# A change to a kernel

A Trainium2 kernel in raw Bass. Each change is traced through the code before it is run; then its result is given, and at the end why.

## The inputs

The reference program's inputs, by name, type and shape:

~~~text
x: float32 [8, 2048, 128]
adj: int32 [8, 2048, 2048]
L0_gnn_W1: float32 [8, 128, 32]
L0_gnn_a1: float32 [8, 64]
L0_gnn_W2: float32 [256, 128]
L0_gnn_a2: float32 [256]
L1_gnn_W_self: float32 [128, 128]
L1_gnn_b_self: float32 [128]
L1_gnn_W_neigh: float32 [128, 128]
L1_gnn_b_neigh: float32 [128]
L1_gnn_gamma: float32 [128]
L1_gnn_beta: float32 [128]
L2_gnn_W: float32 [128, 128]
L2_gnn_a: float32 [64, 1]
L3_gnn_W: float32 [128, 128]
L3_gnn_B: float32 [128, 128]
~~~

## The kernel

This version passes the check below. Parts that the changes do not touch are left out, as marked.

~~~python
from contextlib import ExitStack
import concourse.bass as bass
from concourse import mybir
ALU = mybir.AluOpType
ACT = mybir.ActivationFunctionType
AX = mybir.AxisListType.X
F8 = mybir.dt.float8e4
F32, BF16, F16 = mybir.dt.float32, mybir.dt.bfloat16, mybir.dt.float16
U8, I8, U32, I32 = mybir.dt.uint8, mybir.dt.int8, mybir.dt.uint32, mybir.dt.int32
P = 128
EPS = 1e-5
SLOPE = 0.2
# ... lines 13 to 15 left out
ONE8 = 56
# ... lines 17 to 27 left out
def build(nc, x, adj, W1, a1, W2, a2, Wself, bself, Wneigh, bneigh, gamma, beta, WC, aC, W3, B3, out):
    B, N, F = x.shape
    T = N // P
    LA = Layer("gat_heads", W1.shape[0], W1.shape[2], 1)
# ... lines 32 to 34 left out
    KW = N + KEYS
    SP3 = 3 * F + 2
    ROUNDS = B * T * N // KEYS
    SHARE = 2 * T // LA.H
# ... lines 39 to 45 left out
    with ExitStack() as ctx:
        def sb(name, shape, dt=F32):
            return ctx.enter_context(nc.sbuf_tensor(name, shape, dt))
        def sem(name):
            return ctx.enter_context(nc.semaphore(name))
        A = sb("A", [P, T, N], U8)
        AT = sb("AT", [P, T, N], U8)
# ... lines 53 to 64 left out
        Pbuf = sb("Pbuf", [P, 2, N])
        Rb = sb("Rb", [P, 2, N])
        hT = sb("hT", [P, 2, 2, P])
        iota = sb("iota", [P, N], F16)
# ... lines 69 to 72 left out
        before = sb("before", [T, T + 1])
        selfidx = sb("selfidx", [P, T])
        tmpi = sb("tmpi", [P, T], I32)
# ... lines 76 to 80 left out
        for L in (LA, LB, LC):
            Wf[L] = dict(cat=sb(L.name + "_cat", [P, L.KB, L.H * L.D + 2 * L.H]),
                         f1=sb(L.name + "_f1", [P, L.KB, L.H]), f2=sb(L.name + "_f2", [P, L.KB, L.H]))
        Wsn = sb("Wsn", [P, 2, F])
        W3s = sb("W3s", [P, 2, F])
        rowsb = sb("rowsb", [P, 4, F])
        deg = sb("deg", [P, T])
        lone = sb("lone", [P, T])
        lone_before = sb("lone_before", [P, T])
        selfkey = sb("selfkey", [P, T])
        aii = sb("aii", [P, T])
        small = sb("small", [P, 5, T])
        pooled = sb("pooled", [P, 2, F])
        count = sb("count", [P, 2, 1])
        stats = sb("stats", [P, T, 6])
        f2c = sb("f2c", [P, T, 16])
        Rc = sb("Rc", [P, T, 8])
        q = sb("q", [P, T, 8])
        d = sb("d", [P, T, 8])
        hsum = sb("hsum", [P, LA.H * LA.C])
        hpart = sb("hpart", [P, LA.H * LA.C])
        cmax = sb("cmax", [8, 1])
        cdiag = sb("cdiag", [8, 8])
        rden = sb("rden", [P, T])
        mdeg = sb("mdeg", [T, 2])
        mdegi = sb("mdegi", [T, 2], I32)
        cumf = sb("cumf", [1, T + 1])
        cum = sb("cum", [1, B * (T + 1)], I32)
# ... lines 109 to 115 stand in the diff
        stage_bf = Pbuf[:, 0, :].bitcast(BF16).rearrange("p (u n) -> p u n", u=2)
        PS3 = WHbuf[:, 0:T * SP3 // 2].bitcast(BF16).rearrange("p (t c) -> p t c", t=T)
        A8 = AT[:, :, :].bitcast(F8)
        Y = xcbuf[:, 0:T * F].rearrange("p (t f) -> p t f", t=T)
        Pflat = Pbuf[:, :, :].rearrange("p u n -> p (u n)")
        rest = Pbuf[:, 0, :].rearrange("p (t f) -> p t f", t=T)
        tiles_P = [Pbuf[:, 0, :], Pbuf[:, 1, :]]
        free_P = {LA: 2 * T, LB: 2, LC: 2 * T}
        marks = [half[:, k * (N // 4):(k + 1) * (N // 4)].bitcast(I32)
                 for half in (Hn2[:, :, :].rearrange("p t f -> p (t f)"), Pbuf[:, 0, :]) for k in range(4)]
        V = {L: [buffer[:, :, :].rearrange("p t f -> p (t f)").bitcast(BF16)[:, 0:T * 2 * L.G].rearrange("p (t x) -> p t x", t=T)
                 for buffer in pair] for L, pair in ((LA, (X2, Hn)), (LC, (X, Hn)))}
        def WH(L):
            at = T * LB.C if L is LC else 0
            return WHbuf[:, at:at + T * L.H * L.C].rearrange("p (t h c) -> p t h c", t=T, h=L.H)
        ps = ctx.enter_context(nc.psum_tensor("ps", [P, 8, 512], F32))
        psb = ps[:, :, :].rearrange("p b c -> p (b c)").bitcast(BF16).rearrange("p (b c) -> p b c", b=4)
        table = nc.dram_tensor("table", [N + 1, F], F32, kind="Internal").ap()
# ... lines 134 to 139 stand in the diff
        rrows = nc.dram_tensor("rrows", [3, 8, N], F32, kind="Internal").ap()
        w_in = sem("w_in")
        w_fold = sem("w_fold")
        cchain = sem("cchain")
        consts = sem("consts")
        ready = sem("ready")
        settled = sem("settled")
        zero_in = sem("zero_in")
        x_in = sem("x_in")
        x1_out = sem("x1_out")
        bytes_out = sem("bytes_out")
        x1_in = sem("x1_in")
        A_in = sem("A_in")
        h0_out = sem("h0_out")
        h0_in = sem("h0_in")
# ... lines 155 to 160 stand in the diff
        dg_done = sem("dg_done")
        deg_ps = sem("deg_ps")
        cum_ps = sem("cum_ps")
        lv = sem("lv")
        ln = [dict(root=sem(f"ln{k}_root"), st=sem(f"ln{k}_stats"), v=sem(f"ln{k}_chain"), h=sem(f"ln{k}_done")) for k in range(5)]
        S = {L: {k: sem(f"{L.name}_{k}") for k in (
            "T",
            "hT",
            "W",
            "ev",
            "row",
            "v",
            "hs",
            "hsc",
            "cb",
            "exp",
            "rst",
            "rin0", "rin1",
            "p",
            "pe",
            "sg",
            "sv",
            "sa",
            "e",
            "pv",
        )} for L in (LA, LB, LC)}
        tab_in = sem("tab_in")
        keyed = sem("keyed")
# ... lines 189 to 197 left out
        M = {m: {k: sem(f"{m}_{k}") for k in ("T", "hT", "W", "ev", "y")} for m in ("sage", "pool")}
# ... lines 199 to 211 left out
        def plain(eng):
            eng.wait_ge(ready, 1)
        def settle(eng):
            eng.sem_inc(settled, 1)
# ... lines 216 to 225 left out
        def pipeline(eng, load, heads_of, beside, middle, last_layer):
# ... lines 227 to 229 left out
            if B > 1:
                load(1, False)
                heads_of(1, False)
            if B > 2:
                with eng.Fori(0, B - 2) as b:
# ... lines 235 to 238 left out
            if B > 1:
                beside(B - 1, B - 2)
                middle(B - 2, False)
                last_layer(B - 2, None, False)
            beside(None, B - 1)
            middle(B - 1, True)
            last_layer(B - 1, None, True)
        block = ctx.enter_context(nc.Block())
        @block.sync
        def _(sp):
# ... lines 249 to 260 left out
            for dst, src in loads:
                sp.dma_start(dst, src).then_inc(w_in, 16)
# ... lines 263 to 265 left out
            def of(array, n):
                return array[bass.ds(n, 1)].rearrange("o p c -> (o p) c")
            def tile_of(buffer, t):
                return buffer[:, bass.ds(t, 1), :].rearrange("p o c -> p (o c)")
            def flat(buffer):
                return buffer[:, :, :].rearrange("p t f -> p (t f)")
            def exponentials(L, li, b):
                s = S[L]
                plain(sp)
                sp.wait_ge(s["exp"], b * EXPS[L] + 1)
                sp.dma_start(rrows[li, 0:L.H, :], f1row[0:L.H, :]).then_inc(s["rst"], 16)
                plain(sp)
                sp.wait_ge(s["rst"], b * 16 + 16)
                settle(sp)
            def head_rows(L, li, b, h, u):
                s = S[L]
                plain(sp)
                sp.wait_ge(s["sg"], (b * L.H + h) * T + T)
                settle(sp)
                src = rrows[li, bass.ds(h, 1), :].rearrange("o n -> (o n)")
                sp.dma_start(Rb[:, u, :], src.partition_broadcast(P)).then_inc(s[f"rin{u}"], 16)
            def store_lists(b, t):
                lo = sp.value_load(cum[0:1, bass.ds(b * (T + 1) + t, 1)], min_val=0, max_val=ROUNDS)
                hi = sp.value_load(cum[0:1, bass.ds(b * (T + 1) + t + 1, 1)], min_val=0, max_val=ROUNDS)
                with sp.Fori(lo, hi) as r:
                    plain(sp)
                    sp.wait_ge(idx_ready, r + 1)
                    sp.dma_start(lists[bass.ds(r, 1)].rearrange("o p k -> (o p) k"), found_idx[:, :]).then_inc(list_in, 16)
            def head_lists(lists_of, pair, u):
                graph, start, count = lists_of
                for k in range(count // 2) if u == 0 else range(count // 2, count):
                    store_lists(graph, pair * count + (start + k))
            def load(b, alone):
                with sp.Fori(0, T // 2) as tt:
# ... lines 300 to 309 stand in the diff
                sp.dma_start(h0, flat(Hn)).then_inc(h0_out, 16)
                exponentials(LA, 0, b)
                plain(sp)
                sp.wait_ge(cast_done, b * T + (T + 2))
                sp.wait_ge(at_done, b * T + (T + 2))
                settle(sp)
                for u in range(2):
                    head_rows(LA, 0, b, u, u)
                plain(sp)
                sp.wait_ge(lv, b * LV_CHAIN + LV_CHAIN)
                settle(sp)
                def spill(hh):
                    for k in range(SHARE):
                        sp.dma_start(of(bytes_A, b * T + hh * SHARE + k), tile_of(A, hh * SHARE + k)).then_inc(bytes_out, 16)
                        sp.dma_start(of(bytes_AT, b * T + hh * SHARE + k), tile_of(AT, hh * SHARE + k)).then_inc(bytes_out, 16)
                lists_of = (b, *(LIST_ALL if alone else LIST_LA))
                with sp.Fori(0, LA.H // 2 - 1) as hh:
                    for u in range(2):
                        head_lists(lists_of, hh, u)
                        head_rows(LA, 0, b, hh * 2 + (u + 2), u)
                    spill(hh)
                for u in range(2):
                    head_lists(lists_of, LA.H // 2 - 1, u)
                spill(LA.H // 2 - 1)
                plain(sp)
                sp.wait_ge(S[LA]["pe"], b * (LA.H * T) + LA.H * T + free_P[LA])
                sp.wait_ge(h0_out, b * 16 + 16)
                settle(sp)
                sp.dma_start(flat(Hn), h0).then_inc(h0_in, 16)
                if not alone:
                    restore(b, b)
            def beside(b, other):
                if b is None:
                    restore(other + 1, other)
                    return
                exponentials(LB, 1, b)
                sp.dma_start(Rb[:, 0, :], rrows[1, 0, :].partition_broadcast(P)).then_inc(S[LB]["rin0"], 16)
                if other is not None:
                    store_lists(b, LIST_LB)
                plain(sp)
                sp.wait_ge(ln[1]["h"], b * T + T)
                sp.dma_start(of(h1, b), flat(Hn)).then_inc(x1_out, 16)
                sp.dma_start(of(x1, b), flat(X)).then_inc(x1_out, 16)
                if other is not None:
                    plain(sp)
                    sp.wait_ge(maxima, b)
                    settle(sp)
                sp.dma_start(table[1:N + 1, :].rearrange("(t p) f -> p t f", p=P), Hn[:, :, :]).then_inc(tab_in, 16)
                plain(sp)
                sp.wait_ge(tab_in, b * 16 + 16)
                sp.wait_ge(x1_out, b * 32 + 32)
                sp.wait_ge(bytes_out, b * (2 * T * 16) + 2 * T * 16)
                settle(sp)
            def restore(after, latest):
                plain(sp)
                sp.wait_ge(out_done, after * 16)
                sp.wait_ge(S[LA]["pe"], latest * (LA.H * T) + LA.H * T + free_P[LA])
                settle(sp)
                sp.dma_start(flat(Hn2), of(h1, after - 1)).then_inc(x1_in, 16)
                sp.dma_start(flat(X2), of(x1, after - 1)).then_inc(x1_in, 16)
            def middle(b, alone):
                with sp.Fori(0, T) as t:
                    sp.dma_start(tile_of(AT, t), of(bytes_AT, b * T + t)).then_inc(AT_in, 16)
                exponentials(LC, 2, b)
                for u in range(2):
                    head_rows(LC, 2, b, u, u)
                for pair in range(LC.H // 2):
                    for u in range(2):
                        if not alone:
                            head_lists((b + 1, *LIST_LC), pair, u)
                        if pair < LC.H // 2 - 1:
                            head_rows(LC, 2, b, pair * 2 + u + 2, u)
                plain(sp)
                sp.wait_ge(S[LC]["pe"], b * (LC.H * T) + LC.H * T + free_P[LC])
                settle(sp)
                with sp.Fori(0, T) as t:
                    sp.dma_start(tile_of(AT, t), of(bytes_A, b * T + t)).then_inc(A_in, 16)
            def last_layer(b, following, alone):
                if following is not None:
                    plain(sp)
                    sp.wait_ge(S[LC]["pe"], b * (LC.H * T) + LC.H * T + free_P[LC])
                    settle(sp)
                    load(following, False)
                plain(sp)
                sp.wait_ge(x_done, b + 1)
                sp.dma_start(out[bass.ds(b, 1)].rearrange("o (t p) f -> p (o t) f", p=P), X2[:, :, :]).then_inc(out_done, 16)
            sp.sem_inc(out_done, 16)
            pipeline(sp, load, heads_of, beside, middle, last_layer)
            sp.wait_ge(out_done, B * 16 + 16)
        @block.gpsimd
        def _(pool):
            built = [0]
            def c(ins):
                built[0] += 1
                ins.then_inc(cchain, 1)
                pool.wait_ge(cchain, built[0])
            c(pool.memset(ones[:, :], 1.0))
            c(pool.memset(shiftq[:, :], GQ))
            c(pool.memset(shiftd[:, :], GD))
            c(pool.memset(eps[:, :], EPS))
            c(pool.memset(zero_row[:, :], 0.0))
            c(pool.memset(base[:, :], 0.0))
            c(pool.affine_select(out=ident[:, :], in_=ones[:, :], compare_op=ALU.is_equal, fill=0.0, base=0,
                                 pattern=[[-1, P]], channel_multiplier=1))
            c(pool.affine_select(out=before[:, :], in_=ones[0:T, 0:T + 1], compare_op=ALU.is_gt, fill=0.0, base=0,
                                 pattern=[[1, T + 1]], channel_multiplier=-1))
            c(pool.tensor_copy(identb[:, :], ident[:, :]))
            c(pool.affine_select(out=offdiag[:, :], in_=ones[:, :], compare_op=ALU.not_equal, fill=0.0, base=0,
                                 pattern=[[-1, P]], channel_multiplier=1))
            numbers = Rb[:, 0, :].bitcast(I32)
            c(pool.iota(numbers, [[1, N]], base=1, channel_multiplier=0))
# ... lines 421 to 423 left out
            def greater(v, a, b):
                v(pool.tensor_tensor(b, b, a, ALU.subtract))
                settle(pool)
                v(pool.tensor_scalar(b, b, 3.0e38, 0.0, ALU.min, ALU.max))
                v(pool.tensor_tensor(a, a, b, ALU.add))
            def fetch(r, slot):
                plain(pool)
                pool.wait_ge(list_in, r * 16 + 32)
                pool.dma_start(idx[:, slot, :], lists[bass.ds(r, 1)].rearrange("o p k -> (o p) k")).then_inc(idx_in[slot], 16)
            def rows_of(fetched, slot, dst):
                plain(pool)
                pool.wait_ge(idx_in[slot], fetched * 16)
                settle(pool)
# ... lines 437 to 440 left out
            def number(b, t):
                return pool.value_load(cum[0:1, bass.ds(b * (T + 1) + t, 1)], min_val=0, max_val=ROUNDS)
            def tile(b, t, last):
# ... lines 444 to 447 left out
                    plain(pool)
                    pool.wait_ge(idx_in[1], lo * 16 + 16)
                pool.sem_inc(merged, MERGE)
                with pool.Fori(lo + 1, hi) as r:
                    if last:
                        fetch(r, 1)
                    rows_of(r + 1 if last else r, 1, G)
                    v = Chain(pool, merged, r * MERGE, MERGE)
                    for half in range(2):
                        plain(pool)
                        for k in range(half * KEYS // 2, (half + 1) * KEYS // 2):
                            pool.wait_ge(got[k], r * 16 + 16)
                        if half == 1 and not last:
                            fetch(r + 1, 1)
                        part = slice(half * KEYS // 2, (half + 1) * KEYS // 2)
                        greater(v, best[:, part, :], G[:, part, :])
                    v.end()
                    settle(pool)
                if not last:
                    fetch(hi, 0)
                v = Chain(pool, tree, (b * T + t) * TREE, TREE)
                for width in (4, 2, 1):
                    greater(v, best[:, 0:width, :], best[:, width:2 * width, :])
                settle(pool)
                v(pool.tensor_copy(Agg[:, bass.ds(t, 1), :].rearrange("p o f -> p (o f)"), best[:, 0, :]))
                v.end()
                if not last:
# ... lines 475 to 495 stand in the diff
                plain(act)
                act.wait_ge(ln[k]["v"], b * LN_CHAIN + 5)
                act.activation(small[:, 4, :], small[:, 4, :], ACT.Sqrt, bias=eps[:, 0:1], scale=1.0 / F).then_inc(ln[k]["root"], 1)
                plain(act)
                act.wait_ge(ln[k]["v"], (b + 1) * LN_CHAIN)
                with act.Fori(0, T) as t:
                    act.activation(dst[:, bass.ds(t, 1), :], src[:, bass.ds(t, 1), :], func,
                                   bias=small[:, 1, bass.ds(t, 1)], scale=small[:, 0, bass.ds(t, 1)]).then_inc(ln[k]["h"], 1)
            def prepare(L, b):
                s = S[L]
                with act.Fori(0, T // 2) as tt:
                    for u in range(2):
                        n = b * T + tt * 2 + u
                        plain(act)
                        act.wait_ge(s["T"], n + 1)
                        act.wait_ge(s["W"], n + 1)
                        act.activation(hT[:, u, 0:L.KB, :], ps[:, u, 0:L.KB * P].rearrange("p (k c) -> p k c", k=L.KB),
                                       ACT.Copy).then_inc(s["hT"], 1)
                    for u in range(2):
                        n = b * T + tt * 2 + u
                        plain(act)
                        act.wait_ge(s["W"], n + 3)
                        for k, row in enumerate((f1row, f2row)):
                            act.activation(row[0:L.H, bass.ds(tt * (2 * P) + u * P, P)],
                                           ps[0:L.H, 4 + u, k * P:(k + 1) * P], ACT.Copy).then_inc(s["row"], 1)
                plain(act)
                act.wait_ge(s["v"], b * PREP_CHAIN[L] + 4)
                act.activation(f1row[0:L.H, :], f2row[0:L.H, :], ACT.Exp, bias=shiftq[0:L.H, 0:1], scale=1.0).then_inc(s["exp"], 1)
                plain(act)
                act.wait_ge(s["v"], b * PREP_CHAIN[L] + 7)
                act.activation(q[:, :, 0:L.H], f2c[:, :, 0:L.H], ACT.Exp, bias=shiftq[:, 0:1], scale=1 - SLOPE).then_inc(s["exp"], 1)
                act.activation(d[:, :, 0:L.H], f2c[:, :, 0:L.H], ACT.Exp, bias=shiftd[:, 0:1], scale=SLOPE).then_inc(s["exp"], 1)
                if L is not LB:
                    plain(act)
                    act.wait_ge(s["v"], b * PREP_CHAIN[L] + 9)
                    act.activation(Rc[:, :, 0:L.H], f2c[:, :, L.H:2 * L.H], ACT.Exp, bias=shiftq[:, 0:1], scale=1.0).then_inc(s["exp"], 1)
                plain(act)
                act.wait_ge(s["hs"], b + 1)
                act.activation(hsum[:, 0:L.H * L.C], ps[:, 6, 0:L.H * L.C], ACT.Copy).then_inc(s["hsc"], 1)
            def elu_exp(L, n, h):
                plain(act)
                act.wait_ge(S[L]["pv"], n * POST[L] + MINNED[L] + 2 * POST[L])
                E = xc[:, :, h * L.D:(h + 1) * L.D] if L is LA and isinstance(h, int) else \
                    xc[:, :, bass.ds(h * L.D, L.D)] if L is LA else xcbuf[:, T * F:2 * T * F]
                act.activation(E, E, ACT.Exp).then_inc(S[L]["e"], 1)
            def rounded(L, m, u, k):
# ... lines 542 to 547 left out
                act.activation(v, Zs.rearrange("p (t g c) -> p t g c", t=T, g=2), ACT.Copy).then_inc(s["sa"], 1)
            def signs(L, b, h, u, following, ended):
                s, n = S[L], b * L.H + h
                hs = slice(h, h + 1) if isinstance(h, int) else bass.ds(h, 1)
                plain(act)
                act.wait_ge(s[f"rin{u}"], b * (L.H // 2 * 16) + (h - u) * 8 + 16)
                for jb in range(T):
                    plain(act)
                    act.wait_ge(s["pe"], n * T + (jb + 1 + 2 * T - RING))
                    act.activation(marks[(u * T + jb) % RING].bitcast(I8), Rb[:, u, :], ACT.Sign,
                                   bias=q[:, jb, hs], scale=-1.0).then_inc(s["sg"], 1)
# ... lines 559 to 564 left out
            def heads(L, b):
# ... lines 566 to 568 left out
                settle(act)
                with act.Fori(0, L.H // 2 - 1) as hh:
                    signs(L, b, hh * 2 + 1, 1, True, True)
                    signs(L, b, hh * 2 + 2, 0, True, True)
# ... lines 573 to 575 left out
            def sage_operands(b):
                s = M["sage"]
                with act.Fori(0, T // 2) as tt:
# ... lines 579 to 581 left out
                    act.activation(hT[:, :, :, :], ps[:, 6, :].rearrange("p (u k c) -> p u k c", u=2, k=2),
                                   ACT.Copy).then_inc(s["hT"], 2)
            def operands(m, b, results, following=None):
                with act.Fori(0, T // 2) as tt:
                    if following is not None:
                        cast(following, tt)
                    for u in range(2):
                        n = b * T + tt * 2 + u
                        plain(act)
                        act.wait_ge(M[m]["T"], n + 1)
                        act.wait_ge(M[m]["W"], n + 1)
                        act.activation(hT[:, u, :, :], ps[:, u, 0:2 * P].rearrange("p (k c) -> p k c", k=2),
                                       ACT.Copy).then_inc(M[m]["hT"], 1)
                    if results:
                        for u in range(2):
                            plain(act)
                            act.wait_ge(M[m]["W"], b * T + tt * 2 + (u + 3))
                            act.activation(Y[:, bass.ds(tt * 2 + u, 1), :],
                                           ps[:, 2 + u, 0:F].rearrange("p (o f) -> p o f", o=1), ACT.Copy).then_inc(M[m]["ev"], 1)
            def store_lists(b, t):
                lo = act.value_load(cum[0:1, bass.ds(b * (T + 1) + t, 1)], min_val=0, max_val=ROUNDS)
                hi = act.value_load(cum[0:1, bass.ds(b * (T + 1) + t + 1, 1)], min_val=0, max_val=ROUNDS)
                with act.Fori(lo, hi) as r:
                    plain(act)
                    act.wait_ge(idx_ready, r + 1)
                    act.dma_start(lists[bass.ds(r, 1)].rearrange("o p k -> (o p) k"), found_idx[:, :]).then_inc(list_in, 16)
            def cast(b, tt):
                for u in range(2):
                    n = b * T + tt * 2 + u
# ... lines 611 to 620 stand in the diff
            def heads_of(b, alone):
                norm(0, b, X, Hn, ACT.Relu)
                prepare(LA, b)
                plain(act)
                act.wait_ge(lv, b * LV_CHAIN + LV_CHAIN)
                settle(act)
                plain(act)
                act.wait_ge(h0_out, b * 16 + 16)
                if not (alone or (isinstance(b, int) and b == 1)):
                    act.wait_ge(out_done, b * 16)
                settle(act)
                heads(LA, b)
            def beside(b, other):
                if b is not None:
                    prepare(LB, b)
                if other is not None:
                    sage_operands(other)
                    norm(4, other, Y, Y, ACT.Identity)
                    norm(2, other, X2, Hn2, ACT.Relu)
                if b is not None:
                    elu_exp(LB, b, 0)
                    norm(1, b, X, Hn, ACT.Relu)
            def middle(b, alone):
                prepare(LC, b)
                plain(act)
                act.wait_ge(tab_in, (b + (1 if alone else 2)) * 16)
                act.wait_ge(x1_out, (b + (1 if alone else 2)) * 32)
                settle(act)
                heads(LC, b)
            def last_layer(b, following, alone):
                norm(3, b, X2, Hn2, ACT.Relu)
                plain(act)
                act.wait_ge(ln[3]["h"], b * T + T)
                act.activation(PS3[:, :, 0:F], Hn2[:, :, :], ACT.Copy).then_inc(part, 1)
                for k in (1, 2):
                    plain(act)
                    act.wait_ge(rest_done, b * 2 + k)
                    act.activation(PS3[:, :, k * F:(k + 1) * F], rest, ACT.Copy).then_inc(part, 1)
                if not alone:
                    store_lists(b + 1, LIST_L3)
                plain(act)
                act.wait_ge(part, b * 3 + 3)
                operands("pool", b, True, following)
            act.sem_inc(cast_done, 2)
            for L in (LA, LB, LC):
                act.sem_inc(S[L]["hT"], 2)
                act.sem_inc(S[L]["row"], 4)
                act.sem_inc(S[L]["sg"], 2 * T)
            for m in ("sage", "pool"):
                act.sem_inc(M[m]["hT"], 2)
            act.sem_inc(M["pool"]["ev"], 2)
            act.sem_inc(list_in, 16)
            act.wait_ge(ready, 1)
            pipeline(act, load, heads_of, beside, middle, last_layer)
        @block.vector
        def _(dve):
            def statistics(k, b, src):
                settle(dve)
                with dve.Fori(0, T) as t:
                    dve.bn_stats(stats[:, bass.ds(t, 1), :].rearrange("p o c -> p (o c)"),
                                 src[:, bass.ds(t, 1), :].rearrange("p o c -> p (o c)")).then_inc(ln[k]["st"], 1)
                moments(k, b)
            def moments(k, b):
                deviations(k, b)()
            def deviations(k, b):
                plain(dve)
                dve.wait_ge(ln[k]["st"], (b + 1) * T)
                v = Chain(dve, ln[k]["v"], b * LN_CHAIN, LN_CHAIN)
                mean_e, m2_e, mean_o, m2_o = (stats[:, :, i] for i in (1, 2, 4, 5))
                v(dve.tensor_tensor(small[:, 2, :], mean_e, mean_o, ALU.add))
                v(dve.tensor_tensor(small[:, 3, :], mean_e, mean_o, ALU.subtract))
                v(dve.tensor_tensor(small[:, 4, :], m2_e, m2_o, ALU.add))
                v(dve.scalar_tensor_tensor(small[:, 3, :], small[:, 3, :], F / 4, small[:, 3, :], ALU.mult, ALU.mult))
                v(dve.tensor_tensor(small[:, 4, :], small[:, 4, :], small[:, 3, :], ALU.add))
                def inverse():
# ... lines 696 to 701 left out
            def prepare(L, b):
                s, wh = S[L], WH(L)
                settle(dve)
                with dve.Fori(0, T // 2) as tt:
                    for u in range(2):
# ... lines 707 to 709 left out
                        dve.tensor_copy(wh[:, bass.ds(tt * 2 + u, 1), :, 0:L.D].rearrange("p o h d -> p (o h) d"),
                                        ps[:, 2 + u, 0:L.H * L.D].rearrange("p (h d) -> p h d", h=L.H)).then_inc(s["ev"], 1)
                        dve.tensor_copy(f2c[:, bass.ds(tt * 2 + u, 1), 0:2 * L.H].rearrange("p o h -> p (o h)"),
# ... lines 713 to 739 left out
            def weigh(L, slot, loaded, h, hn, between=()):
# ... lines 741 to 743 left out
                for jb in range(T):
                    plain(dve)
                    dve.wait_ge(s["pe"], hn * T + (jb + 1))
                    dve.scalar_tensor_tensor(tiles_P[jb % 2], Rb[:, slot, :], q[:, jb, h], AT[:, jb, :],
# ... lines 748 to 751 left out
            def split(L, m, h, u, k):
# ... lines 753 to 756 left out
                if k == 0:
                    hs = slice(h, h + 1) if isinstance(h, int) else bass.ds(h, 1)
# ... lines 759 to 764 left out
            def mask(L, hn, u, between=()):
                s = S[L]
                for jb in range(T):
                    k = u * T + jb
                    A32 = AT[:, jb, :].bitcast(I32)
# ... lines 770 to 776 left out
            def finish_head(L, h, hn, lone):
# ... lines 778 to 783 left out
                hsl = slice(h, h + 1) if isinstance(h, int) else bass.ds(h, 1)
                hs = hsum[:, h * C:(h + 1) * C] if isinstance(h, int) else hsum[:, bass.ds(h * C, C)]
# ... lines 786 to 797 left out
                at = slice(h * D, (h + 1) * D) if isinstance(h, int) else bass.ds(h * D, D)
# ... lines 799 to 835 left out
            def heads(L, b, lone, lists=None):
                def head(h, pair, u, following, ended):
# ... lines 838 to 841 left out
                    if lists:
                        graph, start, count = lists
                        share = range(count // 2) if u == 0 else range(count // 2, count)
                        beside += list_tiles(graph, [pair * count + (start + k) for k in share], END_AT + 1)
# ... lines 846 to 851 left out
                settle(dve)
                with dve.Fori(0, L.H // 2 - 1) as hh:
                    head(hh * 2 + 1, hh, 1, True, True)
                    head(hh * 2 + 2, hh + 1, 0, True, True)
# ... lines 856 to 860 left out
            def list_tile(b, t):
                lo = []
                def number(t):
                    settle(dve)
                    return dve.value_load(cum[0:1, bass.ds(b * (T + 1) + t, 1)], min_val=0, max_val=ROUNDS)
                def keys():
                    v = Chain(dve, keyed, (b * T + t) * 3, 3)
                    v(dve.scalar_tensor_tensor(key[:, 0:N], A[:, bass.ds(t, 1), :].rearrange("p o n -> p (o n)"), 0.0, iota[:, :],
                                               ALU.is_gt, ALU.mult))
                    block_keys = key[:, bass.ds(t * P, P)]
                    v(dve.tensor_tensor(block_keys, block_keys, offdiag[:, :], ALU.mult))
                    v(dve.tensor_copy(key[:, N:N + 1], selfkey[:, bass.ds(t, 1)]))
                    v.end()
                    dve.sem_inc(removed, 1)
# ... lines 875 to 877 left out
                def other_rounds():
                    with dve.Fori(lo[0] + 1, number(t + 1)) as r:
# ... lines 880 to 884 left out
            def greatest(r):
                settle(dve)
# ... lines 887 to 893 left out
                settle(dve)
# ... lines 895 to 905 left out
                w = Wf[L]
                for k in range(L.KB):
                    for e, dst in ((0, w["f1"]), (1, w["f2"])):
                        wv = w["cat"][:, k, 0:L.H * L.D].rearrange("p (h d) -> p h d", h=L.H)
                        pv = prod[:, 0:L.H * L.D].rearrange("p (h d) -> p h d", h=L.H)
                        vec = av[:, :, e, :] if L is not LC else av[:, 0:1, e, :].broadcast_to([P, L.H, L.D])
                        f(dve.tensor_tensor(pv, wv, vec, ALU.mult))
                        f(dve.tensor_reduce(dst[:, k, :], pv, AX, ALU.add))
                    f(dve.tensor_copy(w["cat"][:, k, L.H * L.D:L.H * L.D + L.H], w["f2"][:, k, :]))
                    f(dve.tensor_copy(w["cat"][:, k, L.H * L.D + L.H:], w["f1"][:, k, :]))
            f(dve.tensor_tensor(rowsb[:, 0, :], rowsb[:, 0, :], rowsb[:, 1, :], ALU.add))
            for L in (LA, LB, LC):
                dve.sem_inc(S[L]["ev"], 4)
                dve.sem_inc(S[L]["pv"], 2 * POST[L])
            dve.sem_inc(at_done, 2)
            f(dve.memset(key[:, N:KW], 0.0))
            f(dve.memset(lone[:, :], 0.0))
            f(dve.memset(cumf[:, :], 0.0))
            dve.sem_inc(M["sage"]["ev"], 2)
            dve.sem_inc(pool_v, 2 * POOL_CHAIN)
            dve.memset(keys8[:, :], 0.0).then_inc(ready, 1)
            dve.wait_ge(ready, 1)
            def take(b, tt):
                for u in range(2):
                    n = b * T + tt * 2 + u
                    plain(dve)
                    dve.wait_ge(at_ps, n + 3)
                    dve.tensor_scalar(AT[:, :, bass.ds(tt * (2 * P) + u * P, P)],
                                      psb[:, 3, :].rearrange("p (j i) -> p j i", j=T), float(NEG8), None,
                                      ALU.mult).then_inc(at_done, 1)
                    plain(dve)
                    dve.wait_ge(cast_done, n + 3)
                    dve.scalar_tensor_tensor(Dg[:, bass.ds(tt * 2 + u, 1), :].rearrange("p o c -> p (o c)"),
                                             A[:, bass.ds(tt * 2 + u, 1), bass.ds(tt * (2 * P) + u * P, P)].rearrange("p o c -> p (o c)"),
                                             0.0, identb[:, :], ALU.is_gt, ALU.mult).then_inc(dg_done, 1)
            def load(b, alone):
                with dve.Fori(0, T // 2) as tt:
                    take(b, tt)
            def heads_of(b, alone):
                plain(dve)
                dve.wait_ge(x_in, (b + 1) * T * 16)
                statistics(0, b, X)
                v = Chain(dve, lv, b * LV_CHAIN, LV_CHAIN)
                plain(dve)
                dve.wait_ge(dg_done, (b + 1) * T)
                v(dve.tensor_copy(lone_before[:, :], lone[:, :]))
                v(dve.tensor_reduce(aii[:, :], Dg, AX, ALU.add))
                v(dve.tensor_scalar(lone[:, :], deg[:, :], 0.0, None, ALU.is_equal))
                v(dve.tensor_tensor(aii[:, :], deg[:, :], aii[:, :], ALU.subtract))
                v(dve.scalar_tensor_tensor(selfkey[:, :], aii[:, :], 0.0, selfidx[:, :], ALU.is_equal, ALU.mult))
                plain(dve)
                dve.wait_ge(deg_ps, b + 1)
                v(dve.tensor_reduce(mdeg[:, 0:1], ps[0:T, 6, 0:P], AX, ALU.max))
                v(dve.tensor_scalar(mdegi[:, 0:1], mdeg[:, 0:1], float(KEYS - 1), None, ALU.add))
                v(dve.tensor_scalar(mdegi[:, 1:2], mdegi[:, 0:1], 3, None, ALU.arith_shift_right))
                v(dve.tensor_scalar(mdeg[:, 1:2], mdegi[:, 1:2], 2.0, None, ALU.max))
                prepare(LA, b)
                plain(dve)
                dve.wait_ge(cum_ps, b + 1)
                v(dve.tensor_scalar(cumf[:, :], ps[0:1, 5, 0:T + 1], base[:, 0:1], None, ALU.add))
                v(dve.tensor_copy(cum[:, bass.ds(b * (T + 1), T + 1)], cumf[:, :]))
                v(dve.tensor_copy(base[:, :], cumf[:, T:T + 1]))
                v.end()
                if not (alone or (isinstance(b, int) and b == 1)):
                    plain(dve)
                    dve.wait_ge(out_done, b * 16)
                heads(LA, b, lone, (b, *(LIST_ALL if alone else LIST_LA)))
            def sage_sums(b, p):
                plain(dve)
                dve.wait_ge(M["sage"]["W"], b * T + (2 * p + 4))
                dve.tensor_tensor(Y[:, 2 * p:2 * p + 2, :], ps[:, 7, 0:2 * F].rearrange("p (t f) -> p t f", t=2),
                                  rowsb[:, 0:1, :].broadcast_to([P, 2, F]), ALU.add).then_inc(M["sage"]["ev"], 2)
            def sage_statistics(b, p):
                plain(dve)
                dve.wait_ge(M["sage"]["ev"], b * T + (2 * p + 4))
# ... lines 981 to 1002 left out
            def joined(b):
                v = Chain(dve, M["sage"]["y"], b * 3, 3)
# ... lines 1005 to 1013 left out
            def middle(b, alone):
# ... lines 1015 to 1018 left out
                dve.wait_ge(x1_out, (b + (1 if alone else 2)) * 32)
                if alone:
# ... lines 1021 to 1023 left out
            def last_layer(b, following, alone):
# ... lines 1025 to 1032 left out
                if not alone:
                    for work in list_tile(b + 1, LIST_L3):
                        work()
                with dve.Fori(0, T // 2) as tt:
# ... lines 1037 to 1048 left out
                v = Chain(dve, M["pool"]["y"], b, 1)
                plain(dve)
                dve.wait_ge(M["pool"]["ev"], (b + 1) * T + 2)
# ... lines 1052 to 1055 left out
        def _(pe):
            def prepare(L, b, source, arrived, alone=False):
                s, w = S[L], Wf[L]
                W = L.H * L.D + 2 * L.H
# ... lines 1060 to 1062 left out
                if L is LC:
                    plain(pe)
                    pe.wait_ge(S[LB]["pv"], (b + (2 if alone else 3)) * POST[LB] + 3)
# ... lines 1066 to 1096 left out
            def sage_turned(b, p):
                s = M["sage"]
# ... lines 1099 to 1104 left out
            def sage_product(b, p):
                s = M["sage"]
# ... lines 1107 to 1140 left out
            def head(L, hn, u):
# ... lines 1142 to 1144 left out
                for jb in range(T):
                    k = u * T + jb
                    v = V[L][u][:, jb, :]
                    greater = marks[k % RING].bitcast(F8)
                    plain(pe)
                    pe.wait_ge(s["p"], hn * T + (jb + 1))
                    settle(pe)
                    for i in range(T):
                        if jb == 0 and i % (T // 2) == 0:
                            plain(pe)
                            pe.wait_ge(s["pv"], (hn + 1) * POST[L] + (1 + i // (T // 2)))
                            settle(pe)
# ... lines 1157 to 1163 left out
            def heads(L, b):
                plain(pe)
                pe.wait_ge(S[L]["v"], (b + 1) * PREP_CHAIN[L])
                settle(pe)
                with pe.Fori(0, L.H // 2) as hh:
                    for u in range(2):
                        head(L, b * L.H + hh * 2 + u, u)
            def square(m, b, weights, following=None):
                s = M[m]
                for tt in range(T // 2):
                    if m == "pool":
                        for u in range(2):
# ... lines 1176 to 1178 left out
                            settle(pe)
# ... lines 1180 to 1205 left out
            pe.sem_inc(at_ps, 2)
            for L in (LA, LB, LC):
                pe.sem_inc(S[L]["W"], 2)
                pe.sem_inc(S[L]["pe"], free_P[L])
            for m in ("sage", "pool"):
                pe.sem_inc(M[m]["W"], 2)
            pe.wait_ge(ready, 1)
            def transposed(b, tt, u):
                n = b * T + tt * 2 + u
                plain(pe)
                pe.wait_ge(bf_done, n + 1)
                pe.wait_ge(at_done, n + 2)
                for jb in range(T):
                    ins = pe.transpose(psb[:, 3, jb * P:(jb + 1) * P], stage_bf[:, u, jb * P:(jb + 1) * P], identb[:, :])
                ins.then_inc(at_ps, 1)
            def load(b, alone):
                with pe.Fori(0, T // 2) as tt:
                    for u in range(2):
                        transposed(b, tt, u)
            def heads_of(b, alone):
                plain(pe)
                pe.wait_ge(at_done, b * T + (T + 2))
                settle(pe)
                pe.transpose(ps[0:T, 6, 0:P], deg[:, :], ident[:, :]).then_inc(deg_ps, 1)
# ... lines 1230 to 1232 left out
                settle(pe)
# ... lines 1234 to 1244 left out
            def middle(b, alone):
                prepare(LC, b, Hn2, ln[2]["h"], alone)
                heads(LC, b)
            def last_layer(b, following, alone):
# ... lines 1249 to 1251 left out
                pe.wait_ge(A_in, (b + 1) * (T * 16))
                square("pool", b, W3s, following)
            pipeline(pe, load, heads_of, beside, middle, last_layer)
_INS = ["x", "adj", "L0_gnn_W1", "L0_gnn_a1", "L0_gnn_W2", "L0_gnn_a2", "L1_gnn_W_self", "L1_gnn_b_self", "L1_gnn_W_neigh",
        "L1_gnn_b_neigh", "L1_gnn_gamma", "L1_gnn_beta", "L2_gnn_W", "L2_gnn_a", "L3_gnn_W", "L3_gnn_B"]
def kernel(**inputs):
# ... lines 1258 to 1262 left out
    for name in _INS:
        a = np.ascontiguousarray(inputs[name])
        arrays["in_" + name] = a
        args.append(nc.dram_tensor("in_" + name, a.shape, mybir.dt.from_np(a.dtype), kind="ExternalInput").ap())
    out = nc.dram_tensor("out", inputs["x"].shape, F32, kind="ExternalOutput").ap()
# ... lines 1268 to 1270 left out
~~~

## The check

Each version is built for the chip and then run in the instruction-level simulator with its race detector on. The run must end, and the outputs must be finite and agree with the reference within bounds. A version can fail by a data race, a semaphore race, a deadlock, NaN or inf, wrong values, a read of memory that it has not written, or a refusal by the build. The simulator fills memory that was never written with NaN and refuses most reads of bytes that still belong to an earlier tile. The race detector takes semaphore waits and drains, with what follows from them, as order. Queue order serves between TensorE's matmuls and transposes, except in the row-tile case below; on another engine it does not order a compute instruction's write after an earlier compute instruction's read, whatever the distance. It also counts as data races, when nothing orders them, two engines on one PSUM bank and 32-partition quadrant, reads included; two matmuls from different row tiles of one tiling mode into one bank and quadrant; and two Pool instructions in which different Q7 cores both read or both write the same 16 partitions, the cores being counted from each operand's start partition. A wait on an engine's compute instruction covers its earlier compute instructions. Most reads of SBUF or PSUM bytes last written under another tensor's name are refused, padding included.

## Change 1, to the kernel above

~~~diff
--- before.py
+++ after.py
@@ -109,7 +109,6 @@
         base = sb("base", [1, 1])
         keys8 = sb("keys8", [P, KEYS])
         found_idx = sb("found_idx", [P, KEYS], U32)
-        stage_i32 = Rb[:, :, :].bitcast(I32)
         f1row, f2row = Pbuf[0:8, 0, :], Pbuf[0:8, 1, :]
         xc = xcbuf[:, :].rearrange("p (t c) -> p t c", t=T)
         Dg = xcbuf[:, T * F:T * F + T * F // 2].bitcast(BF16).rearrange("p (t c) -> p t c", t=T)
@@ -134,6 +133,7 @@
         x1 = nc.dram_tensor("x1", [B, P, T * F], F32, kind="Internal").ap()
         h1 = nc.dram_tensor("h1", [B, P, T * F], F32, kind="Internal").ap()
         bytes_A = nc.dram_tensor("bytes_A", [B * T, P, N], U8, kind="Internal").ap()
+        adj8 = nc.dram_tensor("adj8", [B * T, P, N], U8, kind="Internal").ap()
         bytes_AT = nc.dram_tensor("bytes_AT", [B * T, P, N], U8, kind="Internal").ap()
         lists = nc.dram_tensor("lists", [ROUNDS + 2, P, KEYS], U32, kind="Internal").ap()
         h0 = nc.dram_tensor("h0", [P, T * F], F32, kind="Internal").ap()
@@ -155,6 +155,7 @@
         AT_in = sem("AT_in")
         adj_in = [sem("adj_in0"), sem("adj_in1")]
         cast_done = sem("cast_done")
+        narrowed = [sem("narrowed0"), sem("narrowed1")]
         bf_done = sem("bf_done")
         at_ps = sem("at_ps")
         at_done = sem("at_done")
@@ -300,10 +301,28 @@
                     for u in range(2):
                         rows = x[bass.ds(b, 1), bass.ds(tt * (2 * P) + u * P, P), :].rearrange("o p f -> (o p) f")
                         sp.dma_start(tile_of(X, tt * 2 + u), rows).then_inc(x_in, 16)
+                def pair(tt):
+                    for u in range(2):
                         plain(sp)
-                        sp.wait_ge(cast_done, b * T + tt * 2 + (u + 1))
-                        src = adj[bass.ds(b, 1), bass.ds(tt * (2 * P) + u * P, P), :].rearrange("o p n -> (o p) n")
-                        sp.dma_start(stage_i32[:, u, :], src).then_inc(adj_in[u], 16)
+                        sp.wait_ge(narrowed[u], b * (T // 2 * 16) + tt * 16 + 16)
+                        settle(sp)
+                        if not (alone and isinstance(tt, int) and tt == 0):
+                            plain(sp)
+                            sp.wait_ge(adj_in[u], b * (T // 2 * 16) + tt * 16)
+                            settle(sp)
+                        sp.dma_start(tile_of(A, tt * 2 + u), of(adj8, b * T + (tt * 2 + u))).then_inc(adj_in[u], 16)
+                if not alone:
+                    plain(sp)
+                    sp.wait_ge(keyed, b * (3 * T) - 3)
+                    settle(sp)
+                pair(0)
+                with sp.Fori(1, T // 2 - 1) as tt:
+                    pair(tt)
+                if not alone:
+                    plain(sp)
+                    sp.wait_ge(keyed, b * (3 * T))
+                    settle(sp)
+                pair(T // 2 - 1)
             def heads_of(b, alone):
                 plain(sp)
                 sp.wait_ge(ln[0]["h"], b * T + T)
@@ -475,21 +494,40 @@
                     plain(pool)
                     pool.wait_ge(idx_in[1], hi * 16)
                 settle(pool)
-            def gather(b):
+            def narrow(b, t, u):
+                rows = adj[bass.ds(b, 1), bass.ds(t * P, P), :].rearrange("o p n -> (o p) n")
+                pool.dma_start(adj8[bass.ds(b * T + t, 1)].rearrange("o p n -> (o p) n"), rows).then_inc(narrowed[u], 16)
+            def gather(b, ahead):
                 plain(pool)
                 pool.wait_ge(tab_in, b * 16 + 16)
                 settle(pool)
+                if ahead:
+                    with pool.Fori(0, T // 2) as tt:
+                        for u in range(2):
+                            plain(pool)
+                            pool.wait_ge(narrowed[u], (b + 2) * (T // 2 * 16) + tt * 16)
+                            settle(pool)
+                            narrow(b + 2, tt * 2 + u, u)
                 fetch(number(b, 0), 0)
                 with pool.Fori(0, T - 1) as t:
                     tile(b, t, False)
                 tile(b, T - 1, True)
                 pool.sem_inc(maxima, 1)
-            gather(0)
-            if B > 1:
-                with pool.Fori(0, B - 1) as b:
+            for b in range(min(B, 2)):
+                for t in range(T):
+                    if b * T + t >= 2:
+                        pool.wait_ge(narrowed[t % 2], (b * T + t) // 2 * 16)
+                    narrow(b, t, t % 2)
+            gather(0, B > 2)
+            if B > 3:
+                with pool.Fori(0, B - 3) as b:
                     plain(pool)
                     pool.wait_ge(M["sage"]["T"], b * T + T)
-                    gather(b + 1)
+                    gather(b + 1, True)
+            for b in range(max(B - 3, 0), B - 1):
+                plain(pool)
+                pool.wait_ge(M["sage"]["T"], b * T + T)
+                gather(b + 1, False)
         @block.scalar
         def _(act):
             def norm(k, b, src, dst, func):
@@ -611,10 +649,9 @@
                     plain(act)
                     act.wait_ge(adj_in[u], (b * (T // 2) + tt + 1) * 16)
                     act.wait_ge(at_ps, n + 1)
-                    act.activation(stage_bf[:, u, :], stage_i32[:, u, :],
-                                   ACT.Copy, accum_out=deg[:, bass.ds(tt * 2 + u, 1)]).then_inc(bf_done, 1)
-                    act.activation(A[:, bass.ds(tt * 2 + u, 1), :], stage_i32[:, u, :].rearrange("p (o n) -> p o n", o=1),
-                                   ACT.Copy, scale=float(ONE8)).then_inc(cast_done, 1)
+                    tile = A[:, bass.ds(tt * 2 + u, 1), :].rearrange("p o n -> p (o n)")
+                    act.activation(stage_bf[:, u, :], tile, ACT.Copy, accum_out=deg[:, bass.ds(tt * 2 + u, 1)]).then_inc(bf_done, 1)
+                    act.activation(tile, tile, ACT.Copy, scale=float(ONE8)).then_inc(cast_done, 1)
             def load(b, alone):
                 with act.Fori(0, T // 2) as tt:
                     cast(b, tt)
~~~

### Trace

1. The diff, hunk by hunk.
 - `stage_i32`, the int32 view of `Rb`, is deleted.
 - DRAM `adj8` `[B*T, P, N]` U8 is added.
 - Semaphores `narrowed[0]` and `narrowed[1]` are added.
 - SP `load`: x rows are all issued first, then `pair(tt)` copies `adj8` tiles into `A` tiles. The old wait on `cast_done` goes; waits on `narrowed`, `adj_in` and `keyed` come.
 - Pool: `narrow` DMAs `adj` into `adj8`; `gather` gains `ahead`, and the outer loop is split into three parts.
 - Activation `cast`: both activations read an `A` tile instead of `stage_i32`, and the second one writes the tile it reads.

2. `adj8` and its operand rules. The old view of `Rb` was I32, so `adj` appears to hold 32-bit integers, and `narrow` therefore casts to U8 during a DMA. The Trainium skill's DMA page ties a cast to the GpSimd queue, and `pool.dma_start` is that queue. The SP copy afterwards is U8 to U8 with no cast. The copy is `[P, N]` on both sides, through `of(adj8, ...)` and `tile_of(A, ...)`. Legal.

3. Counts on `narrowed`. In the opening Pool loop with flat index 0 and 1 there is no wait. At index 2 the wait is `narrowed[0] >= 16`, at 3 `narrowed[1] >= 16`, at 4 `narrowed[0] >= 32`. One DMA per semaphore is in flight, so no partial increments of two transfers mix. After graphs 0 and 1 each semaphore stands at `2*(T//2*16)`. In `gather(0, True)`, tt = 0 waits for `2*(T//2*16)`, which is exactly that, and tt = 1 for 16 more. The last trip continues the same sequence. SP waits for `b*(T//2*16)+tt*16+16`, the completion of its own tile. The counts agree.

4. Do the gathers cover every graph? With B = 1 only `gather(0, False)` runs. With B = 2, `range(0, 1)` adds `gather(1, False)`. With B = 3, `gather(0, True)` narrows graph 2 and `range(0, 2)` runs gathers 1 and 2. With B = 4, `Fori(0, 1)` runs `gather(1, True)`, narrowing graph 3, then `range(1, 3)` runs gathers 2 and 3. Each gather occurs once and each graph is narrowed once.

5. Could Pool's narrowing arrive too late for SP? `load(b+2)` is issued in `last_layer(b, ...)`, and the narrowing of b+2 is issued in `gather(b, True)` right after `tab_in` reaches `b*16+16`. SP issues that table store in `beside(b, ...)`, which comes before the load. No cycle shows here.

6. Is an `A` tile overwritten by SP while graph b-1 still needs it? DVE `keys` reads `A[:, bass.ds(t, 1), :]` under a chain of 3 per tile on `keyed`. `pair(0)` and the middle pairs wait for `b*(3*T) - 3`, so all but the last tile have been keyed; the last pair waits for `b*(3*T)`. The spills that read `A` are waited for in `beside` by `bytes_out >= b*(2*T*16) + 2*T*16`. The definition of `LIST_L3` is left out; that it names tile T-1 fits the `-3` but cannot be shown. Nothing printed contradicts the order.

7. Does moving all x rows ahead of the `cast_done` waits expose `X`? Its readers as `V[LC]` end with `S[LC]["pe"]`, waited for in full before `load(following, False)`. The norm reads end at `ln[1]["h"]`, and the x1 store at `x1_out`, both waited for in `beside`. The first x row never had a `cast_done` wait in front of it, and the whole-buffer waits cover the other tiles alike.

8. `adj_in`. `pair(0)` for the first graph skips its own wait; at tt = 1, `adj_in[u] >= 16` holds back the second DMA on that semaphore. Activation waits `(b * (T // 2) + tt + 1) * 16`, which is full arrival of tile tt. So the first read of the `A` tile follows its write.

9. Now the changed activations:
 `act.activation(stage_bf[:, u, :], tile, ACT.Copy, accum_out=...).then_inc(bf_done, 1)`
 `act.activation(tile, tile, ACT.Copy, scale=float(ONE8)).then_inc(cast_done, 1)`.
 Arithmetic first: bytes 0 and 1 become 0 and 56, which U8 holds, and `deg` sums the unscaled values. The values are right provided the first read finishes ahead of the second instruction's write.

10. What orders that write after the earlier read? Take b = 0, tt = 0, u = 0: instruction one reads `A[:, 0, :]`; instruction two writes the same N bytes in all 128 partitions. Between the two lines stand no `wait_ge`, no drain and not even a `plain(act)` or `settle(act)`. `bf_done` is incremented by the first, but the printed waiter is PE's `pe.wait_ge(bf_done, n + 1)`; Activation does not wait for it. The waits ahead of the pair, on `adj_in` and `at_ps`, concern the arrival of this tile and an earlier transpose. Neither refers to the first activation of this trip.

11. Could queue order serve? The check states that queue order serves between TensorE instructions only, and on another engine does not order a write after an earlier read, whatever the distance. The Trainium skill's PSUM page calls the ScalarE queue strict FIFO, but that is issue order and does not supply the wait the detector asks for. Before the change the first instruction read `stage_i32` and the second read it too, writing `A`, which Activation had not read just before; so this write-after-read pair is new. The second instruction's own read and write of one tile are a single access pattern element by element and are not the trouble.

12. Does the pattern repeat? For u = 1 it is tile 1; at a middle tt it is tiles 2tt and 2tt+1; at the last trip T-2 and T-1. Every pair has it, in `load` and in `operands(..., following)`. It is independent of any schedule.

13. Remaining removal: SP no longer fills `Rb` from `adj`. `Rb` is still written by `head_rows` after `cast_done >= b*T + (T+2)` and by the Pool's iota, so nothing reads `stage_i32` data that no longer arrives. `stage_bf` is still held by `at_ps >= n+1`.

14. Weighing. The semaphore counts, the cast and the SP overwrite of `A` hold as far as the printed lines show. The unordered read and write of one `A` tile by two adjacent activations is met in the first trip of the first graph, on every schedule. The forecast is a data race reported on `A` between the degree-summing activation and the in-place scaling activation.

Verdict before the run: it fails with a data race (chance of passing: 7 in 100).

### Result

The version passed the check. It also gave the right result on a Trainium2 chip.

## Why change 1 passed

A near version failed with a semaphore race:

~~~text
SemaphoreRace: Activation (I-30548) waits for semaphore $115 adj_in0 >= 112, which can be met by SP (I-136) (incremented it to 112) and also by SP (I-155) (incremented it to 128): on hardware the wait may pass after either.
~~~

From that version to this one (the hunks that bear on the fault; 10 others are left out):

~~~diff
--- before.py
+++ after.py
@@ -304,10 +306,10 @@
                         plain(sp)
                         sp.wait_ge(narrowed[u], b * (T // 2 * 16) + tt * 16 + 16)
-                        if not alone:
+                        settle(sp)
+                        if not (alone and isinstance(tt, int) and tt == 0):
+                            plain(sp)
                             sp.wait_ge(adj_in[u], b * (T // 2 * 16) + tt * 16)
-                        elif not isinstance(tt, int):
-                            sp.wait_ge(adj_in[u], tt * 16)
-                        settle(sp)
-                        sp.dma_start(tile_of(A, tt * 2 + u), of(bytes_A, b * T + (tt * 2 + u)).bitcast(U8)).then_inc(adj_in[u], 16)
+                            settle(sp)
+                        sp.dma_start(tile_of(A, tt * 2 + u), of(adj8, b * T + (tt * 2 + u))).then_inc(adj_in[u], 16)
                 if not alone:
                     plain(sp)
~~~

The near version broke at the pair of `adj_in` semaphores, one per `u`, each shared by the `T // 2` transfers of every graph. Activation's wait for `(b * (T // 2) + tt + 1) * 16` is sound only if a later transfer cannot add to the count before the earlier one has landed. The checker's rule, seen in the message, is that a wait must not be met by an increment it did not count, unless that increment is ordered after the wait or after the increments the wait counted.

`psb[:, 3, :]` holds 2048 columns, rearranged with `j=T` blocks of 128, so T is 16 and `T // 2` is 8. In the near version a graph loaded with `alone` waited only under `elif not isinstance(tt, int)`. Its last call, `pair(T // 2 - 1)`, passes the Python int 7 and so had no wait. The transfers for tt = 6 (to 112) and tt = 7 (to 128) could then both be in flight. Those are the two counts in the message. I-136 is likely the loop's DMA and I-155 the last pair's.

Here only `alone and isinstance(tt, int) and tt == 0` skips, so the last pair runs `sp.wait_ge(adj_in[u], b * (T // 2 * 16) + tt * 16)`, which is 112 for graph 0. The DMA page gives the same hazard: two DMAs in flight on one semaphore can fill each other's count.

The trace in hindsight. Step 10 reads the printed lines correctly: no wait stands between the two activations. Steps 11 and 14, which conclude a race from it, went wrong. They made the unordered pair ending in `act.activation(tile, tile, ACT.Copy, scale=float(ONE8))` certain on every schedule. The stated check rule, read literally, does cover a write after an earlier read on Activation, yet the run reported none. The printed text does not pin why. What the steps set aside is that the writer itself reads the same `tile`, behind the first read on a queue the PSUM page calls strict FIFO, and that the first instruction also has an `accum_out`. That either of these satisfies the detector is likely at most; not run separately. Step 11 dismissed the in-place read as beside the point without testing it.

Step 8 was right but incomplete. It tried tt = 0 and 1 and never the last call, `pair(T // 2 - 1)`, an int under `alone`. Trying it would have shown the guard `tt == 0` to be the deciding condition. The remaining counts in steps 3 and 4 recount correctly.

To carry over. Where DMAs share a semaphore and a Python test on the index type or `alone` decides whether to wait, evaluate that test for the first, looped and last peeled calls, and check that each later DMA is ordered after the earlier one's full count or after the wait for that count.
